# A change to a kernel

A Trainium2 kernel in raw Bass. Each change is traced through the code before it is run; then its result is given, and at the end why.

## The inputs

The reference program's inputs, by name, type and shape:

~~~text
x: float32 [128, 32, 128]
ctx_1024: float32 [128, 257, 128]
mask_BxS2_bk0: bool [128, 257]
mask_Bx1x1xS2_if1: int32 [128, 1, 1, 257]
L0_xattn_g1: float32 [128]
L0_xattn_b1: float32 [128]
L0_xattn_g2: float32 [128]
L0_xattn_b2: float32 [128]
L0_xattn_Wq: float32 [128, 1024]
L0_xattn_Wkv: float32 [128, 2048]
L0_xattn_Wout: float32 [1024, 128]
L0_attn_W_in: float32 [128, 128]
L0_attn_b_in: float32 [128]
L0_attn_W_gate: float32 [128, 128]
L0_attn_b_gate: float32 [128]
L0_attn_forget_lambda: float32 [128]
L0_ffn_w_gate: float32 [384, 128]
L0_ffn_w_up: float32 [384, 128]
L0_ffn_w_down: float32 [128, 384]
L1_xattn_W_q: float32 [128, 128]
L1_xattn_b_q: float32 [128]
L1_xattn_W_k: float32 [128, 128]
L1_xattn_b_k: float32 [128]
L1_xattn_W_v: float32 [128, 128]
L1_xattn_b_v: float32 [128]
L1_xattn_W_o: float32 [128, 128]
L1_xattn_b_o: float32 [128]
L1_attn_W_qkv: float32 [128, 384]
L1_attn_b_qkv: float32 [384]
L1_attn_W_proj: float32 [128, 128]
L1_attn_b_proj: float32 [128]
L1_ffn_gate_w: float32 [16, 128]
L1_ffn_w_gate_up: float32 [16, 128, 128]
L1_ffn_w_down: float32 [16, 64, 128]
L1_ffn_shared_w_gate: float32 [352, 128]
L1_ffn_shared_w_up: float32 [352, 128]
L1_ffn_shared_w_down: float32 [128, 352]
L1_ffn_shared_gate_w: float32 [1, 128]
~~~

## The kernel

This version passes the check below. Parts that the changes do not touch are left out, as marked.

~~~python
from contextlib import ExitStack
import numpy as np
import concourse.bass as bass
from concourse import mybir
F32 = mybir.dt.float32
BF16 = mybir.dt.bfloat16
F32R = mybir.dt.float32r
U8 = mybir.dt.uint8
I32 = mybir.dt.int32
ALU = mybir.AluOpType
ACT = mybir.ActivationFunctionType
AX = mybir.AxisListType
ABSMAX = bass.bass_isa.ReduceOp.absmax
ds = bass.ds
P = 128
B, L, D = 128, 32, 128
N_CTX = 257
TOK = B * L
TILES = TOK // P
BPT = P // L
CH = 512
CHUNKS = TOK // CH
H = 16
DH0 = 64
DH1 = D // H
GROUPS = 4
HG = H // GROUPS
# ... lines 28 to 37 left out
E_N, E_FF = 16, 64
PAIRS = E_N // 2
PARTS = 3
SH_FF = 352
SH_BLOCKS = [(0, 128), (128, 128), (256, 96)]
HI, LO = 0, 1
PASSES = ((LO, HI), (HI, LO), (HI, HI))
even = lambda n: n + n % 2
# ... lines 46 to 106 left out
        z_ready, turned, copied = k.sem(f"{name}_z_ready"), k.sem(f"{name}_turned"), k.sem(f"{name}_copied")
# ... lines 108 to 139 left out
def setup(k, io):
    nc = k.nc
    keep = k.keep
    sb = lambda name, shape, dt=F32: keep.enter_context(nc.sbuf_tensor(name, shape, dt))
    k.x = sb("x", [P, TILES * D])
    k.stats = sb("stats", [P, TILES + 1, 6])
    k.ident = sb("ident", [P, P])
# ... lines 147 to 149 left out
    k.zero = sb("zero", [P, 1])
    k.head_of_feature = sb("head_of_feature", [P, H])
    k.head_in_group4 = sb("head_in_group4", [P, BPT * HG])
    k.group_of_feature = sb("group_of_feature", [GROUPS, P])
# ... lines 154 to 162 left out
    k.wq1, k.wk1, k.wv1, k.wo1 = (sb(n, [P, P]) for n in ("wq1T", "wk1T", "wv1T", "wo1T"))
# ... lines 164 to 168 left out
    ROWS = 12
    k.cols = sb("cols", [P, ROWS])
    (k.b_in, k.b_gate, k.lam, k.bq1, k.bk1, k.bv1, k.bq2, k.bk2, k.bv2, k.g2c, k.b2c, k.shg) = (
        k.cols[:, j:j + 1] for j in range(ROWS))
    k.xattn0_weights = ExitStack()
    k.A, k.U = (k.xattn0_weights.enter_context(nc.sbuf_tensor(n, [P, H, P], F32)) for n in ("A", "U"))
    with ExitStack() as stack:
        tb = lambda name, shape, dt=F32: stack.enter_context(nc.sbuf_tensor(name, shape, dt))
        rows = tb("rows", [ROWS, D])
# ... lines 178 to 193 left out
        turned, copied = k.sem("weights_turned"), k.sem("weights_copied")
        stats_ready = k.sem("x_stats_ready")
        rows_ready, mask_ready, mask_stored = k.sem("shared_gate_row"), k.sem("mask_ready"), k.sem("mask_stored")
        first = [(wkv0[:], io["L0_xattn_Wkv"]), (wq0[:], io["L0_xattn_Wq"]),
                 (wout0[:], io["L0_xattn_Wout"].rearrange("(p r) d -> r p d", r=P))]
# ... lines 199 to 232 left out
        half = lambda t, h: t[DH0 * (h % 2):DH0 * (h % 2 + 1), h // 2, :]
# ... lines 234 to 351 left out
def wait(eng, sem, count):
    if not isinstance(count, int) or count > 0:
        eng.wait_ge(sem, count)
def wait_apart(k, eng, sem, count):
    eng.wait_ge(sem, count)
    eng.sem_inc(k.passed, 1)
# ... lines 358 to 365 left out
def live(g, j, ahead, n=B):
    return not isinstance(g, int) or 0 <= 8 * g + j + ahead < n
# ... lines 368 to 370 left out
    k.tailT = stack.enter_context(nc.sbuf_tensor("tailT", [P, B], F32))
# ... lines 372 to 377 left out
        z2_ready, turned, copied = k.sem("lat_z2_ready"), k.sem("lat_turned"), k.sem("lat_copied")
        scaled, affine_ready, stored = k.sem("lat_scaled"), k.sem("lat_affine_ready"), [k.sem(f"lat_stored{u}") for u in range(2)]
        tail_z, tail_scaled, tail_turned, tail_stored = (k.sem(f"ctx_tail_{n}") for n in ("z", "scaled", "turned", "stored"))
# ... lines 381 to 453 left out
        sb = lambda name, shape, dt=F32: stack.enter_context(nc.sbuf_tensor(name, shape, dt))
        psum = lambda name: stack.enter_context(nc.psum_tensor(name, [P, CH], F32))
        sem = k.sem
        raw = sb("a_raw", [P, 8, 2, D])
# ... lines 458 to 463 left out
        kept = sb("a_kept", [P, 2, BPT, N_CTX], BF16)
        bias = sb("a_bias", [P, 8, KEYS0])
        qT = sb("a_qT", [P, 2, 2, BPT, H, L], F32R)
        neg = sb("a_neg", [P, GROUPS, KEYS0])
        nmax = sb("a_nmax", [P, 2, GROUPS])
        prob = sb("a_prob", [P, 2, GROUPS, KEYS0])
        rsum, rinv = sb("a_rsum", [P, 2, GROUPS]), sb("a_rinv", [P, 2, GROUPS])
        probT = sb("a_probT", [P, 3, CH])
        oT = sb("a_oT", [P, H, P])
        score_ps, turn_ps = [psum("a_score0"), psum("a_score1")], [psum("a_turn0"), psum("a_turn1")]
        out_ps, ctx_ps, q_ps, proj_ps = psum("a_out"), psum("a_ctx"), psum("a_q"), psum("a_proj")
        raw_loaded = [sem(f"a_raw_loaded{j}") for j in range(8)]
        kept_loaded = [sem(f"a_kept_loaded{u}") for u in range(2)]
        tail_loaded = [sem(f"a_tail_loaded{u}") for u in range(2)]
        stats_ready, mv_ready, var_ready, rstd_ready = sem("a_stats_ready"), sem("a_mv_ready"), sem("a_var_ready"), sem("a_rstd_ready")
        z_ready, scaled, xn_ready = sem("a_z_ready"), sem("a_scaled"), sem("a_xn_ready")
        ctx_turned, xnT_hi, xnT_ready, keys_hi, keys_ready = (sem(f"a_{n}") for n in ("ctx_turned", "xnT_hi", "xnT_ready", "tile_keys_hi", "tile_keys_ready"))
        q_ready, q_hi, q_copied = sem("a_q_ready"), sem("a_q_hi"), sem("a_q_copied")
        scored, masked, exped, rinv_ready, prob_ready = (sem(f"a_{n}") for n in ("scored", "masked", "exped", "rinv_ready", "prob_ready"))
        turned, probT_ready = [sem(f"a_turned{n}") for n in range(3)], [sem(f"a_probT_ready{n}") for n in range(3)]
        out_ready, oT_ready, proj_ready, x_added = (sem(f"a_{n}") for n in ("out_ready", "oT_ready", "proj_ready", "x_added"))
        zeroed = sem("a_zeroed")
        x_stats_ready = sem("a_x_stats_ready")
        LEAD, LAG = 5, 1
        TKEYS = (P, P, TAIL0)
        def tile_of(g, j, ahead=0):
            return g * 2 + (j + ahead) // 4
# ... lines 491 to 501 left out
                def load_kept(t, u):
                    sp.dma_start(kept[:, u], k.keep0[ds(t * BPT, BPT), :].unsqueeze(0).broadcast_to([P, BPT, N_CTX]))\
                        .then_inc(kept_loaded[u], 16)
# ... lines 505 to 563 left out
                def mask(g, j, grp):
                    s, n, par = g * 8 + j, (j + 1) % 8, (j + 1) % 2
                    if n % 4 == 0 and grp == 0:
                        dve.wait_ge(keys_ready, tile_of(g, j, 1) + 1)
                    wait_apart(k, dve, scored, s * 4 + (5 + grp))
                    nc.vector.tensor_tensor_reduce(
                        out=neg[:, grp, :], in0=score_ps[grp % 2][:, 0:KEYS0], in1=bias[:, n, :], scale=-DH0 ** -0.5,
                        scalar=3.4e38, op0=ALU.add, op1=ALU.min, accum_out=nmax[:, par, grp:grp + 1]).then_inc(masked, 1)
# ... lines 572 to 631 left out
                def exp(g, j, grp):
                    s, par = g * 8 + j, (j + 1) % 2
                    act.wait_ge(masked, s * 4 + (5 + grp))
                    nc.scalar.activation(prob[:, par, grp, :], neg[:, grp, :], ACT.Exp, bias=nmax[:, par, grp:grp + 1],
                                         scale=-1.0, accum_out=rsum[:, par, grp:grp + 1]).then_inc(exped, 1)
# ... lines 637 to 667 left out
                def score(g, j, grp):
                    s, n, un, bn = g * 8 + j, (j + 1) % 8, (j + 1) // 4 % 2, (j + 1) % 4
                    if grp == 0:
                        pe.wait_ge(xnT_ready, s + 2)
                        if bn == 0:
                            pe.wait_ge(keys_ready, tile_of(g, j, 1) + 1)
                            pe.wait_ge(q_copied, tile_of(g, j, 1) * 4 + 4)
                    wait(pe, masked, s * 4 + (3 + grp))
                    for p, (a, c) in enumerate(PASSES):
                        last = nc.tensor.matmul(score_ps[grp % 2][:, 0:even(KEYS0)], qT[:, a, un, bn, 4 * grp:4 * grp + 4, :],
                                                xnT[:, c, n, :], start=(p == 0), stop=(p == len(PASSES) - 1))
                    last.then_inc(scored, 1)
                def turn(g, j, kt):
                    s, m = g * 8 + j, TKEYS[kt]
                    if kt == 0:
                        pe.wait_ge(prob_ready, s + 1)
                        wait(pe, probT_ready[2], s)
                    if kt == 2:
                        wait_apart(k, pe, probT_ready[0], s + 1)
                    for grp in range(GROUPS):
                        last = nc.tensor.transpose(turn_ps[kt % 2][0:m, grp * P:(grp + 1) * P],
                                                   prob[:, j % 2, grp, kt * P:kt * P + m], k.ident[:])
                    last.then_inc(turned[kt], 1)
                def values(g, j, kt):
                    s, m = g * 8 + j, TKEYS[kt]
                    pe.wait_ge(probT_ready[kt], s + 1)
                    if kt == 0:
                        wait(pe, oT_ready, s)
                    if kt == 2 and j % 4 == 0:
                        pe.wait_ge(tail_loaded[j // 4], (g + 1) * 32)
                    lhsT = xn[:, j, kt, :] if kt < 2 else tail[:, j, :]
                    last = nc.tensor.matmul(out_ps[:], lhsT, probT[0:m, kt, :], start=(kt == 0), stop=(kt == 2))
                    if kt == 2:
                        last.then_inc(out_ready, 1)
# ... lines 702 to 748 left out
        sb = lambda name, shape: stack.enter_context(nc.sbuf_tensor(name, shape, F32))
        psum = lambda name: stack.enter_context(nc.psum_tensor(name, [P, CH], F32))
        sem = k.sem
        yT = sb("r_yT", [P, TOK])
# ... lines 753 to 756 left out
        in_ps, rec_ps = [psum("r_in0"), psum("r_in1")], [psum("r_rec0"), psum("r_rec1")]
# ... lines 758 to 810 left out
        squared, rooted, beta_ready, drive_ready, cleared, scanned, turned, added = (
            sem(f"r_{n}") for n in ("squared", "rooted", "beta_ready", "drive_ready", "cleared", "scanned", "turned", "added"))
# ... lines 813 to 916 left out
def ffn0(k, io):
    nc = k.nc
    with ExitStack() as stack:
        sb = lambda name, shape: stack.enter_context(nc.sbuf_tensor(name, shape, F32))
        sem = k.sem
        yT = sb("f_yT", [P, TOK])
# ... lines 923 to 930 left out
        with ExitStack() as st:
# ... lines 932 to 940 left out
            with nc.Block() as block:
# ... lines 942 to 995 left out
                def _(pool):
                    with pool.Fori(0, CHUNKS) as c:
                        cols = ds(c * CH, CH)
# ... lines 999 to 1113 left out
        down_ps, turn_ps = ([stack.enter_context(nc.psum_tensor(f"f_{n}{u}", [P, CH], F32)) for u in range(2)] for n in ("down", "turn"))
        x_stats_ready, o_scaled, o_quantised, down_done, down_copied, turned, added = (
            sem(f"f_{n}") for n in ("x_stats_ready", "o_scaled", "o_quantised", "down_done", "down_copied", "turned", "added"))
        with nc.Block() as block:
            @block.scalar
            def _(act):
                def scale_o(c):
                    o = up[:, :, ds(c * CH, CH)]
                    nc.scalar.activation(o, o, ACT.Identity, bias=k.rne[:], scale=o_inv).then_inc(o_scaled, 1)
                def two_chunks(c, more):
                    for u in range(2):
# ... lines 1125 to 1128 left out
                        nc.scalar.activation(part[:, u, 0:CH], down_ps[u][:], ACT.Copy).then_inc(down_copied, 1)
# ... lines 1130 to 1137 left out
            def _(dve):
# ... lines 1139 to 1142 left out
                def two_chunks(c, more):
                    for u in range(2):
# ... lines 1145 to 1148 left out
                        nc.vector.tensor_tensor(xc, turn_ps[u][:], xc, ALU.add).then_inc(added, 1)
# ... lines 1150 to 1161 left out
            def _(pe):
# ... lines 1163 to 1167 left out
                                                start=(j == 0), stop=(j == FB0 - 1))
                    last.then_inc(down_done, 1)
                with pe.Fori(0, CHUNKS // 2) as g:
                    c = g * 2
                    down(c, 0)
                    down(c, 1)
                    for u in range(2):
                        pe.wait_ge(down_copied, c + (u + 2))
                        pe.wait_ge(added, c + 1)
                        for j in range(4):
                            last = nc.tensor.transpose(turn_ps[u][:, j * P:(j + 1) * P], part[:, u, j * P:(j + 1) * P], k.ident[:])
                        last.then_inc(turned, 1)
def xattn1(k, io):
    nc = k.nc
# ... lines 1182 to 1188 stand in the diff
            layer_norm_T(k, "b_ln", yT)
# ... lines 1190 to 1197 stand in the diff
                def _(sp):
                    sp.dma_start(tail[:], io["ctx_1024"][:, N_CTX - 1, :]).then_inc(tail_loaded, 16)
                    sp.wait_ge(v_copied, 1)
                    sp.dma_start(k.v_tail_dram, v_tail[:]).then_inc(v_stored, 16)
                    sp.wait_ge(v_stored, 16)
                @block.tensor
                def _(pe):
                    def queries(c):
                        for u in range(2):
                            pe.wait_ge(copied, c + (u + 1))
                            nc.tensor.matmul(q_ps[u][:], k.wq1[:], yT[:, ds((c + u) * CH, CH)], start=True, stop=True)\
                                .then_inc(projected, 1)
                    queries(0)
                    queries(2)
                    pe.wait_ge(tail_loaded, 16)
                    nc.tensor.transpose(tail_ps[:], tail[:], k.ident[:]).then_inc(tail_turned, 1)
                    pe.wait_ge(tail_ready, 1)
                    nc.tensor.matmul(v_ps[:], tailT[:], k.wv1[:], start=True, stop=True).then_inc(v_done, 1)
                    with pe.Fori(2, CHUNKS // 2) as g:
                        queries(g * 2)
                @block.scalar
                def _(act):
                    act.sem_inc(copied, 2)
                    with act.Fori(0, CHUNKS // 2) as g:
# ... lines 1222 to 1231 stand in the diff
                    dve.wait_ge(tail_turned, 1)
# ... lines 1233 to 1300 stand in the diff
            @block.gpsimd
# ... lines 1302 to 1513 stand in the diff
        step(t // 4, t % 4)
    with eng.Fori(1, TILES // 4 - 2) as g:
        for u in range(4):
            step(g, u)
    for t in range(TILES - 8, TILES + lag):
        step(t // 4, t % 4)
def live_tile(g, u, ahead):
    return not isinstance(g, int) or 0 <= 4 * g + u + ahead < TILES
def attn1(k, io):
    nc = k.nc
    sem = k.sem
    POOL_HEADS = 12
    with ExitStack() as stack:
        sb = lambda name, shape, dt=F32: stack.enter_context(nc.sbuf_tensor(name, shape, dt))
        psum = lambda name: stack.enter_context(nc.psum_tensor(name, [P, CH], F32))
        mean, rstd = ln_stats(k, stack, "s_ln")
        z, y = sb("s_z", [P, 2, D]), sb("s_y", [P, 4, BPT, HG, L])
        q, keys = sb("s_q", [P, 2, P]), sb("s_keys", [P, 2, P])
        spread = sb("s_spread", [P, 2, BPT, H, L])
        v = sb("s_v", [P, 4, BPT, D])
        shifted, expd = sb("s_shifted", [P, 2, H, L]), sb("s_expd", [P, 2, H, L])
        rmax, rsum, rinv = sb("s_rmax", [P, H]), sb("s_rsum", [P, H]), sb("s_rinv", [P, 2, H])
        probT, out, oT = sb("s_probT", [P, GROUPS, P]), sb("s_out", [P, 2, D]), sb("s_oT", [P, P])
        query_row, mask_row = sb("s_query_row", [L, P], BF16), sb("s_mask_row", [L, H, L], BF16)
        y_ps, qk_ps, v_ps, turn_ps, out_ps, proj_ps = (psum(f"s_{n}_ps") for n in ("y", "qk", "v", "turn", "out", "proj"))
        score_ps = [psum("s_score0"), psum("s_score1")]
        rows_ready, z_ready, y_turned, y_ready, qk_done, q_ready, keys_ready, spread_pool, spread_act, v_done, v_ready, biased = (
            sem(f"s_{n}") for n in ("rows_ready", "z_ready", "y_turned", "y_ready", "qk_done", "q_ready", "keys_ready", "spread_pool",
                                    "spread_act", "v_done", "v_ready", "biased"))
        scored, max_ready, shift_ready, exped, sum_ready, rinv_ready, turned, probT_ready = (
            sem(f"s_{n}") for n in ("scored", "max_ready", "shift_ready", "exped", "sum_ready", "rinv_ready", "turned", "probT_ready"))
        out_done, out_ready, out_turned, oT_ready, proj_done, x_added = (
            sem(f"s_{n}") for n in ("out_done", "out_ready", "out_turned", "oT_ready", "proj_done", "x_added"))
        x_stats_ready = sem("s_x_stats_ready")
        LEAD, LAG = 5, 2
        row_wide = lambda a, n: a.unsqueeze(2).broadcast_to([P, H, n])
        with nc.Block() as block:
            @block.gpsimd
            def _(pool):
                def step(g, u):
                    t = g * 4 + u
                    if live_tile(g, u, 2):
                        n = u % 2
                        wait(pool, keys_ready, t + 3)
                        wait(pool, scored, t + 1)
                        nc.gpsimd.tensor_tensor(
                            spread[:, n, :, 0:POOL_HEADS, :],
                            keys[:, n].rearrange("p (b l) -> p b l", l=L).unsqueeze(2).broadcast_to([P, BPT, POOL_HEADS, L]),
                            k.head_of_feature[:, 0:POOL_HEADS].unsqueeze(1).unsqueeze(3).broadcast_to([P, BPT, POOL_HEADS, L]),
# ... lines 1563 to 1567 left out
                run_tiles(pool, step, LEAD, LAG)
# ... lines 1569 to 1615 left out
            def _(act):
                def step(g, u):
# ... lines 1618 to 1622 left out
                    if live_tile(g, u, 2):
# ... lines 1624 to 1626 left out
                        for h in range(POOL_HEADS, H):
                            last = nc.scalar.activation(spread[:, n, :, h, :], keys[:, n].rearrange("p (b l) -> p b l", l=L), ACT.Copy,
                                                        scale=k.head_of_feature[:, h:h + 1])
# ... lines 1630 to 1650 left out
            def _(pe):
                def step(g, u):
# ... lines 1653 to 1657 left out
                    if live_tile(g, u, 1):
# ... lines 1659 to 1663 left out
                        nc.tensor.matmul(score_ps[n][:], query_row[:], mask_row[:].rearrange("p h l -> p (h l)"), start=True, stop=False,
                                         skip_group_check=True)
                        for b in range(BPT):
                            rows = slice(b * L, (b + 1) * L)
# ... lines 1668 to 1694 left out
                    if live_tile(g, u, 0):
# ... lines 1696 to 1698 left out
                        for grp in range(GROUPS):
                            for b in range(BPT):
                                rows = slice(b * L, (b + 1) * L)
                                cols = slice(grp * HG * DH1, (grp + 1) * HG * DH1)
                                last = nc.tensor.matmul(out_ps[rows, cols], probT[:, grp, rows], v[:, u, b, cols], start=True, stop=True,
                                                        skip_group_check=True)
# ... lines 1705 to 1709 left out
        last = nc.tensor.matmul(out, w(a), x(b), start=(start and n == 0), stop=(stop and n == len(PASSES) - 1))
    return last
def moe_routing(k, yT, y, combT, share, sh_row, weights, loads):
    nc = k.nc
    sem = k.sem
    GRP = CH // P
    with ExitStack() as stack:
        sb = lambda name, shape, dt=F32: stack.enter_context(nc.sbuf_tensor(name, shape, dt))
        psum = lambda name: stack.enter_context(nc.psum_tensor(name, [P, CH], F32))
        logitT = sb("mr_logitT", [E_N, 2, CH])
        logits, rest, marked, first, second = (sb(f"mr_{n}", [P, TILES, E_N]) for n in ("logits", "rest", "marked", "first", "second"))
# ... lines 1721 to 1726 left out
        routed, copied, turned, gathered, y_hi, y_lo, loaded, w_hi, w_lo = (
            sem(f"mr_{n}") for n in ("routed", "copied", "turned", "gathered", "y_hi", "y_lo", "loaded", "w_hi", "w_lo"))
# ... lines 1729 to 1737 left out
                def turn(c, u):
                    pe.wait_ge(gathered, c + (u + 1))
                    wait_apart(k, pe, copied, c + (u + 3))
                    for j in range(GRP):
                        last = nc.tensor.transpose(token_ps[u][:, j * E_N:(j + 1) * E_N], logitT[:, u, j * P:(j + 1) * P],
                                                   k.ident[0:E_N, 0:E_N])
                    last.then_inc(turned, 1)
# ... lines 1745 to 1886 left out
    sem = k.sem
# ... lines 1888 to 1890 left out
        sb = lambda name, shape: stack.enter_context(nc.sbuf_tensor(name, shape, F32))
        yT = sb("m_yT", [P, TOK])
# ... lines 1893 to 1911 left out
        psum = lambda name: stack.enter_context(nc.psum_tensor(name, [P, CH], F32))
        act_in, mul_in = ([psum(f"m_{n}{u}") for u in range(2)] for n in ("g", "h"))
        wide_ps, expert_ps, shared_ps, turn_ps = (psum(f"m_{n}") for n in ("wide", "expert", "shared", "turn"))
# ... lines 1915 to 1920 left out
        experts_copied, shared_taken, total_ready, turned, x_added = (
            sem(f"m_{n}") for n in ("experts_copied", "shared_taken", "total_ready", "turned", "x_added"))
# ... lines 1923 to 2068 left out
    def sem(name):
        k.in_use.append(nc.alloc_semaphore(name=name))
        return k.in_use[-1]
# ... lines 2072 to 2121 left out
def kernel(**inputs):
# ... lines 2123 to 2128 left out
    for name, a in {**inputs, **constants()}.items():
# ... lines 2130 to 2133 left out
        io[name] = nc.dram_tensor(f"in_{name}", a.shape, _mybir.dt.from_np(a.dtype), kind="ExternalInput").ap()
# ... lines 2135 to 2138 left out
~~~

## The check

Each version is built for the chip and then run in the instruction-level simulator with its race detector on. The run must end, and the outputs must be finite and agree with the reference within bounds. A version can fail by a data race, a semaphore race, a deadlock, NaN or inf, wrong values, a read of memory that it has not written, or a refusal by the build. The simulator fills memory that was never written with NaN and refuses most reads of bytes that still belong to an earlier tile. The race detector takes semaphore waits and drains, with what follows from them, as order. Queue order serves between TensorE's matmuls and transposes, except in the row-tile case below; on another engine it does not order a compute instruction's write after an earlier compute instruction's read, whatever the distance. It also counts as data races, when nothing orders them, two engines on one PSUM bank and 32-partition quadrant, reads included; two matmuls from different row tiles of one tiling mode into one bank and quadrant; and two Pool instructions in which different Q7 cores both read or both write the same 16 partitions, the cores being counted from each operand's start partition. A wait on an engine's compute instruction covers its earlier compute instructions. Most reads of SBUF or PSUM bytes last written under another tensor's name are refused, padding included.

## Change 1, to the kernel above

~~~diff
--- before.py
+++ after.py
@@ -1182,7 +1182,7 @@
     sem = k.sem
     with ExitStack() as stack:
         sb = lambda name, shape, dt=F32: stack.enter_context(nc.sbuf_tensor(name, shape, dt))
-        q_all = sb("b_q", [P, 2, TOK], F32R)
+        q_all = sb("b_q", [P, TOK])
         tailT = sb("b_tailT", [P, B])
         with ExitStack() as st:
             yT = st.enter_context(nc.sbuf_tensor("b_yT", [P, TOK], F32))
@@ -1190,8 +1190,8 @@
             tail, v_tail = (st.enter_context(nc.sbuf_tensor(n, [B, D], F32)) for n in ("b_tail", "b_v_tail"))
             q_ps = [st.enter_context(nc.psum_tensor(f"b_q_ps{u}", [P, CH], F32)) for u in range(2)]
             tail_ps, v_ps = (st.enter_context(nc.psum_tensor(n, [P, P], F32)) for n in ("b_tail_ps", "b_v_tail_ps"))
-            projected, copied, split, tail_loaded, tail_turned, tail_ready, v_done, v_copied, v_stored = (
-                sem(f"b_pre_{n}") for n in ("projected", "copied", "split", "tail_loaded", "tail_turned", "tail_ready", "v_done",
+            projected, copied, tail_loaded, tail_turned, tail_ready, v_done, v_copied, v_stored = (
+                sem(f"b_pre_{n}") for n in ("projected", "copied", "tail_loaded", "tail_turned", "tail_ready", "v_done",
                                             "v_copied", "v_stored"))
             with nc.Block() as block:
                 @block.sync
@@ -1222,10 +1222,7 @@
                         c = g * 2
                         for u in range(2):
                             act.wait_ge(projected, c + (u + 1))
-                            cols = ds((c + u) * CH, CH)
-                            for target in (q_all[:, HI, cols], yT[:, cols]):
-                                last = nc.scalar.activation(target, q_ps[u][:], ACT.Identity, bias=k.bq1)
-                            last.then_inc(copied, 1)
+                            nc.scalar.activation(q_all[:, ds((c + u) * CH, CH)], q_ps[u][:], ACT.Identity, bias=k.bq1).then_inc(copied, 1)
                     act.wait_ge(copied, CHUNKS + 2)
                 @block.vector
                 def _(dve):
@@ -1233,68 +1230,69 @@
                     nc.vector.tensor_copy(tailT[:], tail_ps[:]).then_inc(tail_ready, 1)
                     dve.wait_ge(v_done, 1)
                     nc.vector.tensor_copy(v_tail[:], v_ps[:]).then_inc(v_copied, 1)
-                    for c in range(0, CHUNKS, 2):
-                        cols = slice(c * CH, (c + 2) * CH)
-                        dve.wait_ge(copied, c + 4)
-                        nc.vector.tensor_tensor(q_all[:, LO, cols], yT[:, cols], q_all[:, HI, cols], ALU.subtract).then_inc(split, 1)
-                    dve.wait_ge(split, CHUNKS // 2)
         raw = sb("b_raw", [P, 8, 2, D])
-        ctxT = sb("b_ctxT", [P, 8, N_CTX])
+        W0, C0 = 0, P
+        turned_in = sb("b_turned_in", [P, 8, P + N_CTX])
         kept = sb("b_kept", [P, 2, BPT, N_CTX], BF16)
         bias = sb("b_bias", [P, 8, N_CTX])
-        v_row = sb("b_v_row", [GROUPS, 2, BPT, D])
-        v_last = sb("b_v_last", [GROUPS, 8, D])
-        qbd = sb("b_qbd", [P, 2, 4, H, L], F32R)
-        k_whole = sb("b_k_whole", [P, 2, N_CTX])
-        kT = sb("b_kT", [P, 2, 4, even(N_CTX)], F32R)
-        v = sb("b_v", [P, 4, 2, D])
-        neg = sb("b_neg", [P, GROUPS, N_CTX])
+        v_rows = sb("b_v_rows", [P, 2, BPT, D])
+        qbd = sb("b_qbd", [P, 2, BPT, HG, L])
+        kT = sb("b_kT", [P, 4, N_CTX])
+        v = sb("b_v", [P, 8, 2, D])
+        neg = sb("b_neg", [P, 2, GROUPS, N_CTX])
         nmax = sb("b_nmax", [P, 2, GROUPS])
-        prob = sb("b_prob", [P, 2, GROUPS, N_CTX])
-        rsum, rinv = sb("b_rsum", [P, 2, GROUPS]), sb("b_rinv", [P, 2, GROUPS])
-        probT, lastT = sb("b_probT", [P, 2, CH]), sb("b_lastT", [GROUPS, P])
+        prob = sb("b_prob", [P, 4, GROUPS, N_CTX])
+        rsum, rinv = sb("b_rsum", [P, 4, GROUPS]), sb("b_rinv", [P, 4, GROUPS])
+        probT = sb("b_probT", [P, 2, CH])
+        last_part = sb("b_last_part", [P, 2, D])
         weight = sb("b_weight", [P, 2, D])
-        weightT = sb("b_weightT", [P, P])
         own = sb("b_own", [P, BPT, HG, L])
         oT_sum, oT = sb("b_oT_sum", [P, P]), sb("b_oT", [P, P])
         psum = lambda name: stack.enter_context(nc.psum_tensor(name, [P, CH], F32))
-        score_ps, turn_ps = [psum("b_score0"), psum("b_score1")], [psum("b_turn0"), psum("b_turn1")]
-        out_ps, ctx_ps, k_ps, v_ps = psum("b_out"), psum("b_ctx"), psum("b_k"), psum("b_v_ps")
-        weight_ps, last_ps, proj_ps = ctx_ps[:, 2 * P:3 * P], ctx_ps[0:GROUPS, 3 * P:4 * P], out_ps[:, P:2 * P]
+        score_ps = [psum(f"b_score{g}") for g in range(GROUPS)]
+        turn_ps = [psum("b_turn0"), psum("b_turn1")]
+        out_ps, in_ps = psum("b_out"), psum("b_in")
+        proj_ps = out_ps[:, P:2 * P]
         raw_loaded = [sem(f"b_raw_loaded{j}") for j in range(8)]
-        kept_loaded, v_row_loaded = ([sem(f"b_{n}_loaded{u}") for u in range(2)] for n in ("kept", "v_row"))
-        ctx_turned, ctxT_ready, keys_ready, q_ready = sem("b_ctx_turned"), sem("b_ctxT_ready"), sem("b_tile_keys_ready"), sem("b_q_ready")
-        k_done, k_taken, k_hi, k_ready, v_done, v_ready = (sem(f"b_{n}") for n in ("k_done", "k_taken", "k_hi", "k_ready", "v_done", "v_ready"))
+        kept_loaded, v_rows_loaded = ([sem(f"b_{n}_loaded{u}") for u in range(2)] for n in ("kept", "v_rows"))
+        in_turned, in_copied, keys_ready, q_ready = sem("b_in_turned"), sem("b_in_copied"), sem("b_tile_keys_ready"), sem("b_q_ready")
+        k_done, k_ready, v_done, v_ready = (sem(f"b_{n}") for n in ("k_done", "k_ready", "v_done", "v_ready"))
         scored, masked, exped, rinv_ready = (sem(f"b_{n}") for n in ("scored", "masked", "exped", "rinv_ready"))
-        turned, probT_ready = [sem(f"b_turned{n}") for n in range(3)], [sem(f"b_probT_ready{n}") for n in range(3)]
-        out_ready, weight_ready, weight_turned, weightT_ready, own_ready, sum_ready, oT_ready, proj_ready, x_added = (
-            sem(f"b_{n}") for n in ("out_ready", "weight_ready", "weight_turned", "weightT_ready", "own_ready", "sum_ready", "oT_ready",
+        turned, probT_ready = [sem(f"b_turned{n}") for n in range(2)], [sem(f"b_probT_ready{n}") for n in range(2)]
+        out_ready, weight_ready, last_ready, own_ready, sum_ready, oT_ready, proj_ready, x_added = (
+            sem(f"b_{n}") for n in ("out_ready", "weight_ready", "last_ready", "own_ready", "sum_ready", "oT_ready",
                                     "proj_ready", "x_added"))
         x_stats_ready, biased = sem("b_x_stats_ready"), sem("b_biased")
-        LEAD, LAG = 5, 1
+        LEAD, LAG = 5, 2
         def tile_of(g, j, ahead=0):
             return g * 2 + (j + ahead) // 4
+        def upto(g, s, n):
+            return min(s + n, B) if isinstance(g, int) else s + n
         with nc.Block() as block:
             @block.sync
             def _(sp):
                 def load_raw(g, j):
                     sp.dma_start(raw[:, j % 8], io["ctx_1024"][ds(g * 8 + j, 1), 0:2 * P, :].rearrange(
                         "b (t p) d -> p (b t) d", p=P)).then_inc(raw_loaded[j % 8], 16)
-                def load_rows(t, u):
-                    batches = ds(t * BPT, BPT)
-                    sp.dma_start(kept[:, u], k.keep1[batches, :].unsqueeze(0).broadcast_to([P, BPT, N_CTX])).then_inc(kept_loaded[u], 16)
-                    sp.dma_start(v_row[:, u], k.v_tail_dram[batches, :].unsqueeze(0).broadcast_to([GROUPS, BPT, D]))\
-                        .then_inc(v_row_loaded[u], 16)
+                def load_kept(t, u):
+                    sp.dma_start(kept[:, u], k.keep1[ds(t * BPT, BPT), :].unsqueeze(0).broadcast_to([P, BPT, N_CTX]))\
+                        .then_inc(kept_loaded[u], 16)
+                def load_v_rows(t, u):
+                    sp.dma_start(v_rows[:, u], k.v_tail_dram[ds(t * BPT, BPT), :].unsqueeze(0).broadcast_to([P, BPT, D]))\
+                        .then_inc(v_rows_loaded[u], 16)
                 def step(g, j):
                     s, t, u, b = g * 8 + j, tile_of(g, j), j // 4, j % 4
                     if live(g, j, 8):
-                        wait(sp, ctx_turned, s + 1)
+                        wait(sp, in_turned, s + 1)
                         load_raw(g + 1, j)
                     if b == 1 and live(g, j, 8):
-                        wait(sp, k_taken, s + 3)
+                        wait(sp, k_ready, (t + 1) * BPT)
                         wait(sp, keys_ready, t + 1)
-                        load_rows(t + 2, u)
-                load_rows(0, 0)
+                        load_kept(t + 2, u)
+                    if b == 3 and live(g, j, 8):
+                        wait(sp, last_ready, (t + 1) * BPT)
+                        load_v_rows(t + 2, u)
+                load_kept(0, 0)
                 for j in range(3):
                     load_raw(0, j)
                 run_steps(sp, step, LEAD)
@@ -1302,212 +1300,192 @@
             def _(pool):
                 def step(g, j):
                     s, t, u, b = g * 8 + j, tile_of(g, j), j // 4, j % 4
+                    if b == 0 and live(g, j, 4):
+                        wait(pool, scored, t * BPT)
+                        nc.gpsimd.tensor_tensor(
+                            qbd[:, 1 - u], q_all[:, ds((t + 1) * P, P)].rearrange("p (b l) -> p b l", l=L).unsqueeze(2).broadcast_to([P, BPT, HG, L]),
+                            k.head_in_group4[:].rearrange("p (b h) -> p b h", h=HG).unsqueeze(3).broadcast_to([P, BPT, HG, L]),
+                            ALU.mult).then_inc(q_ready, 1)
                     if b == 2 and live(g, j, 0):
                         xt = k.x[:, ds(t * D, D)]
                         nc.gpsimd.tensor_tensor(xt, xt, k.bo[:], ALU.add).then_inc(biased, 1)
-                    if live(g, j, 3):
-                        wait(pool, scored, s * 4)
-                        for half in (HI, LO):
-                            last = nc.gpsimd.tensor_tensor(
-                                qbd[:, half, (j + 3) % 4], q_all[:, half, ds((s + 3) * L, L)].unsqueeze(1).broadcast_to([P, H, L]),
-                                k.head_of_feature[:].unsqueeze(2).broadcast_to([P, H, L]), ALU.mult)
-                        last.then_inc(q_ready, 1)
-                    if live(g, j, 3):
-                        n = (j + 3) % 4
-                        pool.wait_ge(k_hi, s + 4)
-                        nc.gpsimd.tensor_tensor(kT[:, LO, n, 0:N_CTX], k_whole[:, n % 2, :], kT[:, HI, n, 0:N_CTX], ALU.subtract).then_inc(k_ready, 1)
                     if live(g, j, 1):
-                        par = (j + 1) % 2
+                        n, par = (j + 1) % 4, (j + 1) % 2
+                        if n == 0:
+                            pool.wait_ge(v_rows_loaded[(j + 1) // 4 % 2], (g + (j + 1) // 8 + 1) * 16)
+                        pool.wait_ge(exped, s * 4 + 8)
+                        wait(pool, out_ready, s)
+                        nc.gpsimd.tensor_tensor(last_part[:, par].rearrange("p (g f) -> p g f", g=GROUPS),
+                                                v_rows[:, (j + 1) // 4 % 2, n].rearrange("p (g f) -> p g f", g=GROUPS),
+                                                prob[:, n, :, N_CTX - 1:N_CTX].broadcast_to([P, GROUPS, L]), ALU.mult).then_inc(last_ready, 1)
                         pool.wait_ge(rinv_ready, s + 2)
-                        wait(pool, weight_turned, s)
                         nc.gpsimd.tensor_tensor(weight[:, par].rearrange("p (g f) -> p g f", g=GROUPS),
                                                 k.own_value[:].rearrange("p (g f) -> p g f", g=GROUPS),
-                                                rinv[:, par, :].unsqueeze(2).broadcast_to([P, GROUPS, L]), ALU.mult).then_inc(weight_ready, 1)
+                                                rinv[:, n, :].unsqueeze(2).broadcast_to([P, GROUPS, L]), ALU.mult).then_inc(weight_ready, 1)
                     if b == 3 and live(g, j, 8):
                         slots = slice(4 * u, 4 * u + 4)
-                        wait(pool, out_ready, s + 1)
-                        nc.gpsimd.tensor_copy(ctxT[:, slots, N_CTX - 1:N_CTX], tailT[:, ds((t + 2) * BPT, BPT)].unsqueeze(2))
-                        pool.wait_ge(v_row_loaded[u], (g + 2) * 16)
-                        nc.gpsimd.tensor_tensor(v_last[:, slots, :], v_row[:, u],
-                                                k.group_of_feature[:].unsqueeze(1).broadcast_to([GROUPS, BPT, D]), ALU.mult)
+                        wait(pool, k_done, (t + 1) * BPT)
+                        wait(pool, v_done, (t + 1) * BPT)
+                        nc.gpsimd.tensor_copy(turned_in[:, slots, C0 + N_CTX - 1:C0 + N_CTX], tailT[:, ds((t + 2) * BPT, BPT)].unsqueeze(2))
+                        wait(pool, masked, (t + 1) * BPT * GROUPS)
                         wait_apart(k, pool, kept_loaded[u], (g + 2) * 16)
                         nc.gpsimd.tensor_scalar(bias[:, slots, :], kept[:, u], NEG1, -NEG1, ALU.mult, ALU.add).then_inc(keys_ready, 1)
-                for half in (HI, LO):
-                    nc.gpsimd.tensor_copy(kT[:, half, :, N_CTX:], k.zero[:].unsqueeze(1).broadcast_to([P, 4, even(N_CTX) - N_CTX]))
                 run_steps(pool, step, LEAD)
             @block.vector
             def _(dve):
                 def mask(g, j, grp):
-                    s, n, par = g * 8 + j, (j + 1) % 8, (j + 1) % 2
-                    if n % 4 == 0 and grp == 0:
-                        dve.wait_ge(keys_ready, tile_of(g, j, 1) + 1)
-                    wait_apart(k, dve, scored, s * 4 + (5 + grp))
+                    s, n, par = g * 8 + j, (j + 2) % 8, j % 2
+                    if grp == 0:
+                        if n % 4 == 0:
+                            dve.wait_ge(keys_ready, tile_of(g, j, 2) + 1)
+                        wait_apart(k, dve, scored, s + 3)
                     nc.vector.tensor_tensor_reduce(
-                        out=neg[:, grp, :], in0=score_ps[grp % 2][:, 0:N_CTX], in1=bias[:, n, :], scale=-DH1 ** -0.5,
+                        out=neg[:, par, grp, :], in0=score_ps[grp][:, 0:N_CTX], in1=bias[:, n, :], scale=-DH1 ** -0.5,
                         scalar=3.4e38, op0=ALU.add, op1=ALU.min, accum_out=nmax[:, par, grp:grp + 1]).then_inc(masked, 1)
                 def step(g, j):
                     s, t, u, b = g * 8 + j, tile_of(g, j), j // 4, j % 4
-                    if live(g, j, 1):
-                        mask(g, j, 0)
-                        mask(g, j, 1)
+                    if live(g, j, 2):
+                        for grp in range(3):
+                            mask(g, j, grp)
                     if live(g, j, 0):
                         dve.wait_ge(turned[0], s + 1)
                         nc.vector.tensor_copy(probT[:, 0, :], turn_ps[0][:]).then_inc(probT_ready[0], 1)
+                    if live(g, j, 2):
+                        mask(g, j, 3)
                     if live(g, j, 1):
-                        mask(g, j, 2)
-                        mask(g, j, 3)
-                    if live(g, j, 3):
-                        dve.wait_ge(k_done, s + 4)
-                        dve.wait_ge(kept_loaded[(j + 3) // 4 % 2], (g + (j + 3) // 8 + 1) * 16)
-                        wait(dve, k_ready, s + 2)
-                        nc.vector.scalar_tensor_tensor(k_whole[:, (j + 3) % 2, :], k_ps[:, 0:N_CTX], k.bk1,
-                                                       kept[:, (j + 3) // 4 % 2, (j + 3) % 4, :], ALU.add, ALU.mult).then_inc(k_taken, 1)
+                        n = (j + 1) % 4
+                        dve.wait_ge(exped, s * 4 + 8)
+                        wait(dve, weight_ready, s - 2)
+                        nc.vector.reciprocal(rinv[:, n, :], rsum[:, n, :]).then_inc(rinv_ready, 1)
                     if live(g, j, 0):
                         dve.wait_ge(out_ready, s + 1)
-                        dve.wait_ge(weightT_ready, s + 1)
-                        nc.vector.tensor_tensor(own[:, b].rearrange("p h l -> p (h l)"), out_ps[:, 0:P], weightT[:], ALU.mult)\
-                            .then_inc(own_ready, 1)
-                    if live(g, j, 1):
-                        par = (j + 1) % 2
-                        dve.wait_ge(exped, s * 4 + 8)
-                        wait(dve, weight_ready, s)
-                        nc.vector.reciprocal(rinv[:, par, :], rsum[:, par, :]).then_inc(rinv_ready, 1)
-                    if live(g, j, 4):
-                        dve.wait_ge(ctx_turned, s + 5)
-                        nc.vector.tensor_copy(ctxT[:, (j + 4) % 8, 0:2 * P], ctx_ps[:, 0:2 * P]).then_inc(ctxT_ready, 1)
-                    if b == 0 and live(g, j, -1):
+                        dve.wait_ge(in_copied, s + 5)
+                        nc.vector.tensor_tensor(own[:, b].rearrange("p h l -> p (h l)"), out_ps[:, 0:P], turned_in[:, (j + 4) % 8, W0:W0 + P],
+                                                ALU.mult).then_inc(own_ready, 1)
+                    if b == 1 and live(g, j, -4):
                         dve.wait_ge(biased, t)
                         dve.wait_ge(proj_ready, t)
                         xt = k.x[:, ds((t - 1) * D, D)]
                         nc.vector.tensor_tensor(xt, proj_ps, xt, ALU.add).then_inc(x_added, 1)
+                    if live(g, j, 4):
+                        n = (j + 4) % 4
+                        dve.wait_ge(k_done, s + 5)
+                        dve.wait_ge(kept_loaded[(j + 4) // 4 % 2], (g + (j + 4) // 8 + 1) * 16)
+                        nc.vector.scalar_tensor_tensor(kT[:, n, :], turn_ps[0][:, 0:N_CTX], k.bk1, kept[:, (j + 4) // 4 % 2, n, :],
+                                                       ALU.add, ALU.mult).then_inc(k_ready, 1)
+                    if b == 1 and live(g, j, -4):
                         wait_apart(k, dve, x_added, t)
                         tile_stats(k, t - 1).then_inc(x_stats_ready, 1)
                     if b == 3 and live(g, j, 0):
                         dve.wait_ge(own_ready, s + 1)
+                        wait(dve, oT_ready, t)
                         nc.vector.tensor_reduce(oT_sum[:], own[:].rearrange("p b h l -> p b l h"), AX.X, ALU.add).then_inc(sum_ready, 1)
                 run_steps(dve, step, LEAD, LAG)
                 dve.wait_ge(x_stats_ready, TILES)
             @block.scalar
             def _(act):
                 def exp(g, j, grp):
-                    s, par = g * 8 + j, (j + 1) % 2
-                    act.wait_ge(masked, s * 4 + (5 + grp))
-                    nc.scalar.activation(prob[:, par, grp, :], neg[:, grp, :], ACT.Exp, bias=nmax[:, par, grp:grp + 1],
-                                         scale=-1.0, accum_out=rsum[:, par, grp:grp + 1]).then_inc(exped, 1)
+                    s, n, par = g * 8 + j, (j + 2) % 4, j % 2
+                    act.wait_ge(masked, s * 4 + (9 + grp))
+                    nc.scalar.activation(prob[:, n, grp, :], neg[:, par, grp, :], ACT.Exp, bias=nmax[:, par, grp:grp + 1],
+                                         scale=-1.0, accum_out=rsum[:, n, grp:grp + 1]).then_inc(exped, 1)
                 def step(g, j):
                     s, t, u, b = g * 8 + j, tile_of(g, j), j // 4, j % 4
-                    if live(g, j, 1):
+                    if live(g, j, 2):
+                        wait(act, last_ready, s - 1)
+                        wait(act, rinv_ready, s - 1)
                         exp(g, j, 0)
-                        exp(g, j, 1)
-                    if b == 0 and live(g, j, -1):
-                        act.wait_ge(sum_ready, t)
-                        nc.scalar.activation(oT[:], oT_sum[:], ACT.Identity, bias=k.bv1).then_inc(oT_ready, 1)
                     if live(g, j, 0):
                         act.wait_ge(turned[1], s + 1)
                         nc.scalar.activation(probT[:, 1, :], turn_ps[1][:], ACT.Copy).then_inc(probT_ready[1], 1)
-                        act.wait_ge(weight_turned, s + 1)
-                        wait(act, own_ready, s)
-                        nc.scalar.activation(weightT[:], weight_ps, ACT.Copy).then_inc(weightT_ready, 1)
-                        nc.scalar.activation(lastT[:], last_ps, ACT.Copy).then_inc(probT_ready[2], 1)
-                    if live(g, j, 1):
-                        exp(g, j, 2)
-                        exp(g, j, 3)
-                    if live(g, j, 3):
-                        act.wait_ge(v_done, s + 4)
-                        nc.scalar.activation(v[:, (j + 3) % 4], v_ps[:, 0:2 * P].rearrange("p (t d) -> p t d", d=D), ACT.Copy)\
+                    if live(g, j, 4) or live(g, j, 0):
+                        first = W0 if live(g, j, 0) else C0
+                        end = C0 + 2 * P if live(g, j, 4) else C0
+                        act.wait_ge(in_turned, s + 5)
+                        nc.scalar.activation(turned_in[:, (j + 4) % 8, first:end], in_ps[:, first:end], ACT.Copy).then_inc(in_copied, 1)
+                    if live(g, j, 2):
+                        for grp in range(1, GROUPS):
+                            exp(g, j, grp)
+                    if b == 0 and live(g, j, -1):
+                        act.wait_ge(sum_ready, t)
+                        wait(act, proj_ready, t - 1)
+                        nc.scalar.activation(oT[:], oT_sum[:], ACT.Identity, bias=k.bv1).then_inc(oT_ready, 1)
+                    if live(g, j, 4):
+                        act.wait_ge(v_done, s + 5)
+                        nc.scalar.activation(v[:, (j + 4) % 8], turn_ps[1][:, 0:2 * P].rearrange("p (t d) -> p t d", d=D), ACT.Copy)\
                             .then_inc(v_ready, 1)
-                        n = (j + 3) % 4
-                        act.wait_ge(k_taken, s + 4)
-                        nc.scalar.activation(kT[:, HI, n, 0:N_CTX], k_whole[:, n % 2, :], ACT.Copy).then_inc(k_hi, 1)
                 run_steps(act, step, LEAD, LAG)
             @block.tensor
             def _(pe):
-                def score(g, j, grp):
-                    s, n = g * 8 + j, (j + 1) % 4
-                    if grp == 0:
-                        pe.wait_ge(k_ready, s + 2)
-                        pe.wait_ge(q_ready, s + 2)
-                    wait(pe, masked, s * 4 + (3 + grp))
-                    for p, (a, c) in enumerate(PASSES):
-                        last = nc.tensor.matmul(score_ps[grp % 2][:, 0:even(N_CTX)], qbd[:, a, n, 4 * grp:4 * grp + 4, :], kT[:, c, n, :],
-                                                start=(p == 0), stop=(p == len(PASSES) - 1))
+                def score(g, j):
+                    s, n, tile = g * 8 + j, (j + 2) % 4, (j + 2) // 4 % 2
+                    pe.wait_ge(k_ready, s + 3)
+                    if n == 0:
+                        pe.wait_ge(q_ready, tile_of(g, j, 2) + 1)
+                    wait(pe, masked, s * 4 + 8)
+                    for grp in range(GROUPS):
+                        rows = slice(grp * 32, grp * 32 + 32)
+                        last = nc.tensor.matmul(score_ps[grp][:, 0:N_CTX], qbd[rows, tile, n], kT[rows, n, :], start=True, stop=True)
                     last.then_inc(scored, 1)
                 def turn(g, j, kt):
-                    s = g * 8 + j
-                    if kt == 0:
-                        pe.wait_ge(exped, s * 4 + 4)
-                    if kt < 2:
-                        for grp in range(GROUPS):
-                            last = nc.tensor.transpose(turn_ps[kt][:, grp * P:(grp + 1) * P],
-                                                       prob[:, j % 2, grp, kt * P:(kt + 1) * P], k.ident[:])
-                    else:
-                        last = nc.tensor.transpose(last_ps, prob[:, j % 2, :, N_CTX - 1], k.ident[:])
+                    for grp in range(GROUPS):
+                        last = nc.tensor.transpose(turn_ps[kt][:, grp * P:(grp + 1) * P],
+                                                   prob[:, j % 4, grp, kt * P:(kt + 1) * P], k.ident[:])
                     last.then_inc(turned[kt], 1)
                 def values(g, j, kt):
-                    s, b = g * 8 + j, j % 4
+                    s = g * 8 + j
                     pe.wait_ge(probT_ready[kt], s + 1)
-                    if kt == 0:
-                        pe.wait_ge(v_ready, s + 1)
-                        wait(pe, own_ready, s)
-                        if b == 1 and live(g, j, -4):
-                            pe.wait_ge(x_added, tile_of(g, j))
-                    if kt < 2:
-                        for grp in range(GROUPS):
-                            rows = slice(grp * 32, grp * 32 + 32)
-                            nc.tensor.matmul(out_ps[rows, 0:P], v[:, j % 4, kt, rows], probT[:, kt, grp * P:(grp + 1) * P],
-                                             start=(kt == 0), stop=False, skip_group_check=True)
-                    else:
-                        nc.tensor.matmul(out_ps[:, 0:P], v_last[:, j, :], lastT[:], start=False, stop=True,
-                                         skip_group_check=True).then_inc(out_ready, 1)
+                    for grp in range(GROUPS):
+                        rows = slice(grp * 32, grp * 32 + 32)
+                        last = nc.tensor.matmul(out_ps[rows, 0:P], v[:, j, kt, rows], probT[:, kt, grp * P:(grp + 1) * P],
+                                                start=False, stop=(kt == 1), skip_group_check=True)
+                    return last
                 def step(g, j):
                     s, t, u, b = g * 8 + j, tile_of(g, j), j // 4, j % 4
-                    here, ahead = live(g, j, 0), live(g, j, 1)
+                    here, ahead = live(g, j, 0), live(g, j, 4)
+                    if live(g, j, 2):
+                        score(g, j)
+                    if here:
+                        pe.wait_ge(exped, s * 4 + 4)
+                        pe.wait_ge(k_ready, upto(g, s, 4))
+                        turn(g, j, 0)
+                        pe.wait_ge(v_ready, upto(g, s, 4))
+                        turn(g, j, 1)
+                    if here or ahead:
+                        wait(pe, in_copied, s + 4)
+                        if here:
+                            pe.wait_ge(weight_ready, s + 1)
+                            last = nc.tensor.transpose(in_ps[:, W0:W0 + P], weight[:, j % 2], k.ident[:])
+                        if ahead:
+                            n = (j + 4) % 8
+                            pe.wait_ge(raw_loaded[n], (g + (j + 4) // 8 + 1) * 16)
+                            for kt in range(2):
+                                last = nc.tensor.transpose(in_ps[:, C0 + kt * P:C0 + (kt + 1) * P], raw[:, n, kt, :], k.ident[:])
+                        last.then_inc(in_turned, 1)
+                    if here:
+                        wait(pe, own_ready, s)
+                    if b == 1 and live(g, j, -4):
+                        pe.wait_ge(oT_ready, t)
+                        nc.tensor.matmul(proj_ps, oT[:], k.wo1[:], start=True, stop=True, skip_group_check=True).then_inc(proj_ready, 1)
+                    if here:
+                        if b == 2 and live(g, j, -4):
+                            pe.wait_ge(x_added, t)
+                        pe.wait_ge(last_ready, s + 1)
+                        nc.tensor.matmul(out_ps[:, 0:P], last_part[:, j % 2], k.ident[:], start=True, stop=False, skip_group_check=True)
+                        values(g, j, 0)
+                        values(g, j, 1).then_inc(out_ready, 1)
                     if ahead:
-                        score(g, j, 0)
-                        score(g, j, 1)
-                    if here:
-                        turn(g, j, 0)
-                        turn(g, j, 1)
-                    if here:
-                        pe.wait_ge(ctxT_ready, s + 4 if live(g, j, 3) else B)
-                        turn(g, j, 2)
-                        pe.wait_ge(weight_ready, s + 1)
-                        nc.tensor.transpose(weight_ps, weight[:, j % 2], k.ident[:]).then_inc(weight_turned, 1)
-                    if ahead:
-                        score(g, j, 2)
-                        score(g, j, 3)
-                    if live(g, j, 3):
-                        n = (j + 3) % 8
-                        pe.wait_ge(ctxT_ready, s + 4)
+                        n = (j + 4) % 8
+                        pe.wait_ge(in_copied, s + 5)
                         if n % 4 == 0:
-                            pe.wait_ge(keys_ready, tile_of(g, j, 3) + 1)
-                        wait(pe, k_taken, s + 3)
-                        nc.tensor.matmul(k_ps[:, 0:N_CTX], k.wk1[:], ctxT[:, n, :], start=True, stop=True).then_inc(k_done, 1)
-                    if here:
-                        values(g, j, 0)
-                    if live(g, j, 3):
-                        n = (j + 3) % 8
-                        wait(pe, v_ready, s + 3)
+                            pe.wait_ge(keys_ready, tile_of(g, j, 4) + 1)
+                        wait(pe, k_ready, s + 4)
+                        nc.tensor.matmul(turn_ps[0][:, 0:N_CTX], k.wk1[:], turned_in[:, n, C0:C0 + N_CTX], start=True, stop=True).then_inc(k_done, 1)
+                        wait(pe, v_ready, s + 4)
                         for kt in range(2):
-                            last = nc.tensor.matmul(v_ps[:, kt * D:(kt + 1) * D], ctxT[:, n, kt * P:(kt + 1) * P], k.wv1[:],
+                            last = nc.tensor.matmul(turn_ps[1][:, kt * D:(kt + 1) * D], turned_in[:, n, C0 + kt * P:C0 + (kt + 1) * P], k.wv1[:],
                                                     start=True, stop=True)
                         last.then_inc(v_done, 1)
-                    if here:
-                        values(g, j, 1)
-                    if b == 0 and live(g, j, -1):
-                        pe.wait_ge(oT_ready, t)
-                        nc.tensor.matmul(proj_ps, oT[:], k.wo1[:], start=not here, stop=True, skip_group_check=True).then_inc(proj_ready, 1)
-                    if here:
-                        values(g, j, 2)
-                    if live(g, j, 4):
-                        n = (j + 4) % 8
-                        pe.wait_ge(raw_loaded[n], (g + (j + 4) // 8 + 1) * 16)
-                        wait(pe, ctxT_ready, s + 4)
-                        if here:
-                            pe.wait_ge(weightT_ready, s + 1)
-                        for kt in range(2):
-                            last = nc.tensor.transpose(ctx_ps[:, kt * P:(kt + 1) * P], raw[:, n, kt, :], k.ident[:])
-                        last.then_inc(ctx_turned, 1)
                 run_steps(pe, step, LEAD, LAG)
 def run_tiles(eng, step, lead, lag):
     for t in range(-lead, 4):
~~~

### Trace

1. The hunks in order.
- `q_all` becomes F32 `[P, TOK]`, and the sem `split` goes.
- The ACT query copy writes only `q_all`. The DVE split loop goes.
- Buffers: `turned_in` (8 slots of 385) replaces `ctxT` and `weightT`. `v_rows`, `last_part`, a smaller `qbd` and F32 `kT` come in. `prob`, `rsum` and `rinv` get 4 slots, `v` gets 8, `neg` gets 2. Banks: 4 score, 2 turn, `b_out`, `b_in`. LAG is 2.
- SP: kept and v_rows loads are separate, with new waits.
- Pool: per-tile `qbd`, `last_part`, `weight`, tail column, bias.
- DVE: masks two contexts ahead, rinv one ahead, k four ahead.
- ACT: same distances, with one combined `in_ps` copy.
- PE: row-tiled scores, `in_ps` transposes, k and v through `turn_ps`, projection at b==1.

2. Pre-block. `q_ps[u]` of chunk c+u is rewritten after `copied >= c+u+1`. With the initial 2, that is the copy of chunk c+u-2. ACT ends on `copied >= CHUNKS+2`. The removed `split` wait guarded only the LO half, which no longer exists.

3. Space. In bytes per partition: q_all -16384, ctxT to turned_in +4096, v_row and v_last to v_rows -4096, qbd -12288, k_whole and kT -6200, v +4096, neg +4112, prob +8224. Net is about -18 KB, so space shrinks. PSUM is 4+2+2 = 8 banks, and the pre-block banks left with `st`.

4. Loads. s=-5 loads raw 3 and v_rows tile 0. s=-3 loads raw 5 and kept tile 1. s=-1 loads v_rows tile 1. At s=0 raw slot 0 is reloaded after `in_turned >= 1`; PE's count after step s is s+5, so 1 is context 0 turned. Kept slot u is reloaded at b=1 after `k_ready >= (t+1)*4` and `keys_ready >= t+1`, both readers of tile t. v_rows waits for `last_ready >= (t+1)*4`. Pool's `(g+(j+1)//8+1)*16` at j=7 gives g+2 for slot 0, tile 2g+2, which is right.

5. Does `turned_in` get read unwritten? At s=-4 PE transposes raw only, so ACT's `first=C0`, `end=C0+256`. Column C0+256 comes from Pool at s=-5, and PE waits `keys_ready >= 1` before the k matmul. From s=0 to 123 ACT copies 0:384, all written by PE. From 124 it copies 0:128. Slot reuse after 8 steps: ACT waits `in_turned >= s+5`, PE work issued after the old k and v matmuls and after PE's `own_ready` waits. Closed.

6. Scores. `qbd[rows, tile, n]` is K=32, M=128, N=257. Each group has its own row tile and its own bank, so no two row tiles share a bank and quadrant. The start partitions 0/32/64/96 are those the Trainium skill's TensorE page allows. That page also says matmuls complete in program order, so one increment on group 3 covers all. Feature 32g+f multiplied by the head-in-group mask gives rows (h,l), matching the masks later. `scored` now counts contexts: PE step s reaches s+3, and DVE waits s+3. PE's next score waits `masked >= 4(s+1)+8 = 4(s+3)`, all four masks. The F32R evenness pad is not needed by the F32 width 257 that is now read.

7. `qbd` reuse. At b=0 Pool writes slot 1-u for tile t+1 after `scored >= 4t`, all of tile t-1. s=-4 gives t=-1: tile 0, slot 0. PE wants it at s=-2 with `q_ready >= 1`.

8. `neg` and `nmax` with parity j%2. At s=2 the mask of context 4 overwrites context 2. DVE at s=1 waited `exped >= 12`, context 2's four exps. Ordered.

9. `prob` slot (s+2)%4. At s=4 context 6 replaces context 2: ACT waits `last_ready >= 3` and `rinv_ready >= 3`, and waited `turned[1] >= 3` at step 2. All three readers are covered. `rinv` slot n waits `weight_ready >= s-2`, context s-3.

10. `weight` and `last_part` have two slots and the old `weight_turned` wait is gone. Can Pool overwrite `weight[par]` before its transpose? Pool waits `out_ready >= s`, context s-1, which PE issues after that weight transpose. It stands earlier in the same step, so it covers both buffers.

11. `turn_ps`. turn(0) waits `k_ready >= s+4`, context s+3 taken by DVE. At s=125..127 `upto` gives 128, which is reachable. turn(1) waits `v_ready` likewise. The k matmul comes after `probT_ready[0]`, the v matmul after `probT_ready[1]`. For s<0 the `k_ready` and `v_ready` waits s+4 serve. `in_ps` is guarded by `in_copied >= s+4`.

12. `out_ps` is shared with the projection. At s=5 PE waits `own_ready >= 5` and projects. It then writes columns 0:P in the same bank with start=True, without waiting for `x_added`. Does DVE read `proj_ps` meanwhile? DVE first waits `out_ready >= 6` in that step, so it reads after those matmuls. At s=6 PE waits `x_added >= 1`. At s=129 nothing else writes the bank, and `oT_ready >= 32` follows every own read. The projection's start clears bits before the new group's start, and the identity matmul sets them on 128 columns, so start=False values accumulate.

13. Algebra. `last_part[(h,l),(g,f)]` through the identity gives out[(g,f),(h,l)], the tail term. The tail value lacks bias as the others do, and `bv1` is added in oT.

14. `own` is rewritten by DVE at s=4t+4 after DVE's reduce at 4t+3, and ACT's `sum_ready` wait has moved behind `in_copied`. Is the write after the read still ordered? DVE's masks at 4t+4 follow the reduce. ACT exp(0) waits `masked`, then ACT makes `in_copied`, and DVE waits `in_copied >= s+5` before own. Such a mask exists even at s=124, so the order holds. `oT_sum` waits `oT_ready >= t`, and `oT` waits `proj_ready >= t-1`.

15. Is there a cycle? In step s PE goes score, turns, `in_ps`, values, k, v. Values need DVE's probT copy, ACT's copy, and Pool's `last_ready` and `weight_ready` of step s-1. ACT's later exps need mask 3, which needs only turn 0. DVE's own needs out and `in_copied`, both before ACT's `sum_ready` wait. PE's `oT_ready` at b=1 needs ACT's step s-1 and DVE's reduce at s-2. Pool's keys for tile t' are made at 4t'-5 and needed at 4t'-4. No cycle appears.

16. The end. LAG 2 reaches s=129: b=1, t=32, `proj_ready`, `biased` and `x_added` all reach 32. The body of `run_steps` is left out; `run_tiles` shows the same form with the lag in its last range.

17. Operand legality. DVE instructions have at most one PSUM input, Pool touches only SBUF from partition 0, and the broadcasts have three free dimensions.

18. No fault was found. The riskiest access is the write to `out_ps` beside the projection at b=1, closed by DVE's `out_ready >= s+1` wait. The moved `sum_ready` comes next, closed by `in_copied`. Some doubt stays with the unseen `run_steps`. The forecast is a pass.

Verdict before the run: it passes the check (chance of passing: 84 in 100).

### Result

The version passed the check. It also gave the right result on a Trainium2 chip.

## Why change 1 passed

A near version failed with a data race:

~~~text
RaceCondition: Single-core race (core 0)
WRITE(b_v_rows) without proper synchronization with prior op WRITE(b_v_rows) that updates b_v_rows_loaded0 to 16, but this WRITE only waited on b_v_rows_loaded0 >= 0 since its last clear or decrement (28 increments before that are not counted). Both are SDMA packets (numbered per (queue, engine) ring, over the whole run, in the order their producers registered them): prior is packets on HWDGE queue of SP (qSPDynamicHW) engines 0,1,2,3,4,5,6,7,8,9,10,11,12,13,14,15 (#275 on engine 0); current is packets on HWDGE queue of SP (qSPDynamicHW) engines 0,1,2,3,4,5,6,7,8,9,10,11,12,13,14,15 (#277 on e [cut]
[cut]
~~~

From that version to this one:

~~~diff
--- before.py
+++ after.py
@@ -1296,5 +1296,4 @@
                 for j in range(3):
                     load_raw(0, j)
-                load_v_rows(0, 0)
                 run_steps(sp, step, LEAD)
             @block.gpsimd
~~~

The start-up loads are the easy place to break. `run_steps` is left out; with `LEAD` 5, taken to start at s=-5 as `run_tiles` does with `-lead`, SP's first step has g=-1, j=3, b=3. `live(g, j, 8)` holds (-8+3+8=3), t is -2 and u is 0, so `load_v_rows(t + 2, u)` already loads tile 0 into slot 0. `wait(sp, last_ready, (t + 1) * BPT)` asks for -4 and emits nothing. Besides the raw loads of contexts 0 to 2, the prologue holds `load_kept(0, 0)`, which is needed because its b=1 step would be s=-7, and no `load_v_rows(0, 0)`.

The near version adds `load_v_rows(0, 0)`. Two DMAs then write `v_rows[:, 0]`, both raising `b_v_rows_loaded0`, with no wait between: the message's WRITE against WRITE, the second having waited for `>= 0`. The rule comes from the message and from the DMA page: a wait for the full completion count orders one DMA's write after another DMA's write of the same bytes, a shared queue does not.

Later reloads wait for `last_ready >= (t + 1) * BPT`, which follows Pool's wait on `v_rows_loaded` and its reads. Elsewhere the order rests on `out_ready >= s` for `weight` and `last_part`, `x_added` at b=2 for `proj_ps`, and `in_copied` for `own`.

The trace in hindsight. The forecast was right. Step 4 decided the near version's point: "s=-5 loads raw 3 and v_rows tile 0", so the slot is filled once, though it did not remark that a prologue load would collide. Steps 9 to 12 and 14 close the buffer and bank risks, and their counts hold on recount. False: step 17, "the broadcasts have three free dimensions"; only the `qbd` product has three, `[P, BPT, HG, L]`, while `last_part` and `weight` use `[P, GROUPS, L]`, two. This changes nothing. Step 16 and the start at s=-5 in step 4 rest on the left-out `run_steps`; the pass is consistent with both. The run also bears out step 15, which found no cycle.

To carry over. When a load moves into a software-pipelined step with its own phase, work out which first trips of the lead-in already issue it, and keep a prologue load only for tiles that no such trip loads; a wait with a count of zero or less orders nothing there.
